# A change to a kernel

A Trainium2 kernel in raw Bass. Each change is traced through the code before it is run; then its result is given, and at the end why.

## The inputs

From the reference program:

~~~python
kernel_name = 'mk_xattn_ffn_d2_seqx_r4_1d46a8'
~~~

The reference program's inputs, by name, type and shape:

~~~text
x: float32 [2, 1024, 256]
ctx_1024: float32 [2, 77, 256]
fside_1x1xSxS2_0: float32 [1, 1, 1024, 77]
mask_BxSxS2_if1: int32 [2, 1024, 77]
L0_xattn_Wq: float32 [256, 256]
L0_xattn_Wk: float32 [256, 256]
L0_xattn_Wv: float32 [256, 256]
L0_xattn_Wo: float32 [256, 256]
L0_ffn_router_w: float32 [32, 256]
L0_ffn_router_bias: float32 [32]
L0_ffn_gate_w: float32 [32, 128, 256]
L0_ffn_up_w: float32 [32, 128, 256]
L0_ffn_down_w: float32 [32, 256, 128]
L0_ffn_sgate_w: float32 [512, 256]
L0_ffn_sup_w: float32 [512, 256]
L0_ffn_sdown_w: float32 [256, 512]
L1_xattn_Wq: float32 [256, 256]
L1_xattn_bq: float32 [256]
L1_xattn_Wk: float32 [256, 256]
L1_xattn_bk: float32 [256]
L1_xattn_Wv: float32 [256, 256]
L1_xattn_bv: float32 [256]
L1_xattn_Wo: float32 [256, 256]
L1_xattn_bo: float32 [256]
L1_ffn_gate_w: float32 [8, 256]
L1_ffn_gate_b: float32 [8]
L1_ffn_expert_bias: float32 [8]
L1_ffn_w1: float32 [8, 256, 1024]
L1_ffn_b1: float32 [8, 1024]
L1_ffn_w2: float32 [8, 1024, 256]
L1_ffn_b2: float32 [8, 256]
~~~

## The kernel

This version passes the check below. Parts that the changes do not touch are left out, as marked.

~~~python
from contextlib import ExitStack
import concourse.bass as bass
import numpy as np
from concourse import mybir
F32 = mybir.dt.float32
BF16 = mybir.dt.bfloat16
I32 = mybir.dt.int32
U32 = mybir.dt.uint32
ALU = mybir.AluOpType
ACT = mybir.ActivationFunctionType
AX = mybir.AxisListType
P = 128
B, S, D = 2, 1024, 256
S2 = 77
N = B * S
NT = N // P
# ... lines 17 to 21 left out
H, DH = 16, 16
HG = 4
NG = H // HG
PC = (H * S2 + P - 1) // P
LASTROWS = H * S2 - (PC - 1) * P
VC = DH + 1
E0, TOPK, F0 = 32, 4, 128
FS = 512
# ... lines 30 to 34 left out
TILES0 = (N * TOPK - E0) // P + E0
# ... lines 36 to 41 left out
HEAD0 = [P * c // S2 for c in range(PC)]
# ... lines 43 to 48 stand in the diff
def need(eng, sem, n):
    if not isinstance(n, int) or n > 0:
# ... lines 51 to 53 left out
def turns(tiles, v, n=4):
    return (tiles - v + n - 1) // n
def build(nc, A):
    ctx = ExitStack()
    with ctx:
        def sb(name, shape, dt=F32):
            return ctx.enter_context(nc.sbuf_tensor(name, shape, dt))
        def sem(name):
            return ctx.enter_context(nc.semaphore(name))
        def cut(region, at, shape, dt=F32):
            n = int(np.prod(shape))
            words = n if dt in (F32, I32, U32) else (n + 1) // 2
            v = region[:, at:at + words]
            if dt != F32:
                v = v.bitcast(dt)
            if len(shape) > 1:
                names = "abcd"[:len(shape)]
                v = v.rearrange(f"p ({' '.join(names)}) -> p {' '.join(names)}",
                                **dict(zip(names, shape)))
            return v, at + words
        v_rows = [nc.dram_tensor(f"v_rows{l}", (B, H * S2, DH), F32).ap() for l in range(2)]
        xn_d = [nc.dram_tensor(f"normed{l}", (N, D), F32).ap() for l in range(2)]
# ... lines 76 to 78 left out
        R2 = sb("R2", [P, E1 * FC1 * D])
        X = sb("X", [P, NT * D])
        U = sb("U", [P, UW])
        gu_w, _ = cut(R1, 0, (KC, E0, 2 * F0))
# ... lines 83 to 87 left out
        sgu_w, o = cut(R2, o, (KC, 2 * FS))
        sdown_w, o = cut(R2, o, (FS // P, D))
# ... lines 90 to 92 left out
        kbd, vbd, bias = [None, None], [None, None], [None, None]
        kbd[0], o = cut(R2, o, (B * KC, HG, S2))
        vbd[0], o = cut(R2, o, (B * PC, 3 * VC))
        bias[0], o = cut(R2, o, (TB, S2))
        assert o <= E1 * FC1 * D
        w2_w, _ = cut(R2, 0, (E1, FC1, D))
        x, _ = cut(X, 0, (NT, D))
# ... lines 100 to 104 left out
        bias[1], o = cut(U, o, (NT, S2))
        temp_at = o
# ... lines 107 to 110 left out
        yg, _ = cut(R1, 2 * KC * F1, (NYG * TOPK, D))
# ... lines 112 to 138 left out
        b2_b, _ = cut(R1, 2 * KC * F1 + NYG * TOPK * D, (E1, D))
# ... lines 140 to 150 left out
        hs = [None, None]
        o = temp_at
        hs[0], o = cut(U, o, (FS,))
        hs[1], o = cut(U, o, (FS,))
        th, o = cut(U, o, (FS,))
        hsT, o = cut(U, o, (FS // P, P))
# ... lines 157 to 175 left out
        ident = sb("ident", [P, P])
        tri = sb("tri", [P, P], BF16)
        ones16 = sb("ones16", [P, P], BF16)
        iota = sb("iota", [P, P])
        iota_e = iota[:, 0:E0]
        iota16 = sb("iota16", [P, P], BF16)
# ... lines 182 to 194 left out
        xT = sb("xT", [P, KC, P])
        xrT = sb("xrT", [P, KC, P])
# ... lines 197 to 206 left out
        m8 = [sb(f"m8_{i}", [P, 8]) for i in range(2)]
# ... lines 208 to 216 stand in the diff
        for i in range(4):
            if i == 3:
                at = o
            v, at = cut(R2, at, (TOPK, P), BF16)
            oh_row.append(v)
            v, at = cut(R2, at, (TOPK, 2, PLAN0), BF16)
            oh_tile.append(v)
        o = at
        tile_i, o = cut(R2, o, (NT * TOPK,), I32)
        row_i, o = cut(R2, o, (NT * TOPK,), I32)
# ... lines 227 to 236 stand in the diff
        er, o = cut(U, o, (NT,))
        rk = sb("rk", [P, NT * TOPK])[:, :]
# ... lines 239 to 242 left out
        idx_all = sb("idx_all", [P, PLAN0], I32)
# ... lines 244 to 249 left out
        plan_e = sb("plan_e", [1, PLAN0], I32)
        y0 += [xr[0][:, :], xr[1][:, :]]
# ... lines 252 to 258 stand in the diff
        phases = [0]
        def phase_barrier(eng, k):
            eng.drain().then_inc(phase_end, 1)
            eng.wait_ge(phase_end, 5 * k)
# ... lines 263 to 271 left out
        bias_in = [sem("bias0_in"), sem("bias1_in")]
# ... lines 273 to 288 left out
        AT, ATL = Sems("at"), [Sems(f"at{l}", gath=NYG) for l in range(2)]
        RT, RTL = Sems("rt", saved=2), [Sems("rt0"), Sems("rt1")]
        R0, R1S = RTL
        SH = Sems("sh", rows=4, gu_mm=2)
        EX = [Sems("ex0", gath=NXG, out=4), Sems("ex1", gath=4, gath3=2, out=4)]
        block = ctx.enter_context(nc.Block())
        place = [0]
# ... lines 296 to 307 left out
        def par(j, n=2):
            return (place[0] + j) % n
        def attention_steps(step, last=NT + 2):
# ... lines 311 to 325 stand in the diff
            steps(eng, step, -5, E1, PLAN1 - 8, TILES1 - 1, 4)
        def load_expert(eng, regs, i, v, ne):
            if isinstance(i, int) and i < E1 and ne == E1:
# ... lines 329 to 339 left out
        def on(t, j, tiles=NT):
            return not isinstance(t, int) or 0 <= t + j < tiles
# ... lines 342 to 358 left out
        def _(sp):
# ... lines 360 to 373 left out
            sp.dma_start(sgu_w, A["sgu"]).then_inc(shared_in, 16)
            sp.dma_start(sdown_w, A["sdown"]).then_inc(shared_in, 16)
            for name in ("Wk", "Wv", "Wq", "Wo"):
                sp.dma_start(attn_w[1][name], A[f"L1_{name}"]).then_inc(attn_in[1], 16)
# ... lines 378 to 384 stand in the diff
                e = bass.ds(k * EP, EP)
                save_rows(sp, 0, 2 * k, 0)
                sp.dma_start(gu_w[:, :, e, :], A["gu"][:, :, e, :]).then_inc(experts0_in, 16)
# ... lines 388 to 399 left out
            sp.dma_start(down_w[:, E0 - EP:, :], A["down"][:, E0 - EP:, :]).then_inc(experts0_in, 16)
            sp.wait_ge(RT["xt_mm"], NT)
            for u in range(2):
# ... lines 403 to 411 stand in the diff
                sp.wait_ge(EX[0]["y"], i + 1)
                sp.dma_start(y_d[bass.ds(i * P, P), :], y0[par(0, 4)]).then_inc(EX[0]["out"][par(0, 4)], 16)
# ... lines 414 to 420 stand in the diff
                             x[:, bass.ds(t, 1), :].rearrange("p a n -> p (a n)")).then_inc(RTL[1]["x_saved"], 16)
# ... lines 422 to 427 stand in the diff
                            sp.wait_ge(AT[(None, "q_mm", "pv_mm", "ot_mm")[g]], NT + t + (None, 5, 3, 3)[g])
                        if t < 2:
                            e = 4 * t + g
                            sp.dma_start(b2_b[:, e], A["b2"][:, e].partition_broadcast(P)).then_inc(b12_in, 16)
# ... lines 432 to 438 left out
            def first_weights(i):
                if on(i, 0, TILES1):
# ... lines 441 to 443 left out
                    need(sp, EX[1]["h_mm"], 2 * (i - 1))
# ... lines 445 to 451 stand in the diff
            tri_f = chosen[:, 0:2 * P // E0, :].rearrange("p t e -> p (t e)").bitcast(F32)
            pool.dma_start(tri_f, A["tri"]).then_inc(tri_in, 16)
            pool.wait_ge(tri_in, 16)
            nc.gpsimd.tensor_copy(tri[:, :], tri_f)
            def attention(l):
                T, TL = AT, ATL[l]
                def step(t):
# ... lines 459 to 493 left out
            pool.wait_ge(R0["idx_all"], 1)
            for i in range(TILES0):
# ... lines 496 to 502 stand in the diff
                pool.wait_ge(RT["saved"][u], 16 * NT)
            pool.wait_ge(R1S["x_saved"], 16 * NT)
            pool.wait_ge(R0["idx_all"], 2)
# ... lines 506 to 508 left out
            def rows(i):
# ... lines 510 to 518 left out
            for s in range(-4, TILES1):
# ... lines 520 to 523 left out
                if on(s, 0, TILES1):
# ... lines 525 to 531 stand in the diff
            act.wait_ge(kv_w_in, 32)
            act.dma_start(x[:, FIRST:, :], A["x"][:, FIRST:, :]).then_inc(x_rest_in, 16)
# ... lines 534 to 540 left out
            def attention(l):
# ... lines 542 to 557 left out
                def step(t):
# ... lines 559 to 562 left out
                    if on(t, 2):
# ... lines 564 to 569 stand in the diff
                        ins = exps(t, n, 0)
# ... lines 571 to 595 left out
                    if on(t, 0):
                        act.wait_ge(T["ot_mm"], n + 1)
                        act.activation(oT[:, :, :].rearrange("p c n -> p (c n)"), bank[7][:, 0:D],
                                       ACT.Copy).then_inc(T["ot"], 1)
# ... lines 600 to 608 stand in the diff
                T, n = AT, 2 * NT - 1
                act.wait_ge(T["pt_mm"], 3 * n + 2)
                act.activation(pT[:, 4:8, :].rearrange("p c n -> p (c n)"), bank[6][:, :], ACT.Copy).then_inc(T["pt"], 1)
# ... lines 612 to 615 left out
                act.activation(oT[:, :, :].rearrange("p c n -> p (c n)"), bank[7][:, 0:D], ACT.Copy).then_inc(T["ot"], 1)
                for m in (n, n + 1):
# ... lines 618 to 638 stand in the diff
                if on(s, 3, TILES0):
                    act.wait_ge(X0["xt_mm"], s + 4)
# ... lines 641 to 645 left out
                if on(s, 2, TILES0):
                    act.wait_ge(X0["h_mm"], s + 3)
                    need(act, X0["h"], s + 1)
                    act.activation(th0[u], bank[2 + u][:, 0:F0], ACT.Silu).then_inc(X0["th"], 1)
# ... lines 650 to 656 stand in the diff
            act.activation(list1, bank[0][:, 0:P], ACT.Copy).then_inc(R1S["listed"], 1)
            X1 = EX[1]
            def experts1(s):
# ... lines 660 to 666 left out
                if on(s, 1, TILES1):
# ... lines 668 to 670 left out
                    for c in range(FC1 // 2):
                        ins = act.activation(hT1[v][:, c, :], bank[1 + 2 * v][:, c * P:(c + 1) * P], ACT.Relu,
# ... lines 673 to 679 stand in the diff
        def _(pe):
            def keep_busy(n, b=7):
                for _ in range(n):
                    pe.matmul(bank[b][:, :], ones16[:, :], ones16[:, 0:1].to_broadcast([P, 512]), start=True, stop=True)
# ... lines 684 to 686 left out
            def kv_v_mm(l):
                K, W = KV, attn_w[l]
                if l == 0:
                    pe.wait_ge(kv_w_in, 32)
                else:
                    pe.wait_ge(attn_in[1], 16 * 6)
                for b in range(B):
                    for c in range(KC):
                        mm = pe.matmul(kv_v[l][b], ctxT[:, c, b * S2:(b + 1) * S2], W["Wv"][:, c, :],
                                       start=(c == 0), stop=(c == KC - 1))
                    mm.then_inc(K["v_mm"], 1)
            def kv_k_mm(l):
                K, W = KV, attn_w[l]
                if l == 1:
                    pe.wait_ge(K["v_sb"], 2 * B)
                for m in range(KC):
                    for c in range(KC):
                        mm = pe.matmul(kv_k[l][m], W["Wk"][:, c, m * P:(m + 1) * P], ctxT[:, c, :],
                                       start=(c == 0), stop=(c == KC - 1))
                    mm.then_inc(K["k_mm"], 1)
# ... lines 707 to 709 left out
            def attention(l):
# ... lines 711 to 748 left out
                def weigh(t, n):
# ... lines 750 to 752 left out
                    for c in range(PC):
                        if c in (0, 4, 8):
                            pe.wait_ge(T["pt"], 3 * n + c // 4 + 1)
                        rows = P if c < PC - 1 else LASTROWS
# ... lines 757 to 782 left out
                def step0(t):
# ... lines 784 to 804 left out
                    if on(t, 2):
                        if t == -2:
                            pe.wait_ge(KV["v_sb"], B)
                            pe.wait_ge(KV["k_bd"], B * KC)
# ... lines 809 to 815 stand in the diff
# ... lines 816 to 821 left out
# ... lines 822 to 828 stand in the diff
                    n, u = t + NT, par(0)
                    TL = ATL[1]
# ... lines 831 to 833 left out
                    if on(t, 2):
# ... lines 835 to 840 stand in the diff
                        pe.wait_ge(T["ot"], n)
                    if on(t, -3):
                        pe.wait_ge(TL["chosen"], t - 2)
# ... lines 844 to 866 left out
                    if on(t, -1):
                        pe.wait_ge(RT["xn"], n)
                        if on(t, 2):
# ... lines 870 to 877 stand in the diff
                def turned(c, dst):
                    rows = min(P, H * S2 - c * P)
                    return pe.transpose(dst[0:rows, :], sc[u][:, c * P:c * P + rows], ident[:, :])
                def pv(c):
                    rows = P if c < PC - 1 else LASTROWS
# ... lines 883 to 963 left out
            def ranks():
                dst = bank[7][:, :].rearrange("p (t e) -> p t e", t=NT)
                pe.wait_ge(RT["planned"], 1)
                pe.matmul(dst, tri[:, :], chosen[:, :, :], start=True, stop=True, skip_group_check=True)
                for t in range(NT - 1):
                    mm = pe.matmul(dst[:, t + 1:, :], ones16[:, :],
                                   chosen[:, t:t + 1, :].to_broadcast([P, NT - 1 - t, E0]),
# ... lines 971 to 977 stand in the diff
                                   stop=(t == NT - 1))
# ... lines 979 to 985 stand in the diff
# ... lines 986 to 1003 left out
            def pick_rows1():
# ... lines 1005 to 1067 stand in the diff
            pe_experts = [pe.alloc_register(f"pe_expert{i}") for i in range(8)]
            def experts0(s):
# ... lines 1070 to 1091 left out
                if on(s, 0, TILES0):
# ... lines 1093 to 1095 left out
                    pe.matmul(bank[6 + u][:, 0:D], hT0[u], down_w[:, bass.ds(e, 1), :].rearrange("p a n -> p (a n)"),
                              start=True, stop=True).then_inc(X0["dn_mm"], 1)
                if on(s, 5, PLAN0) and (s + 5) % 4 == 0 or s == -3:
# ... lines 1099 to 1113 stand in the diff
            X1 = EX[1]
            pe.wait_ge(w2_in, 16 * 4 * E1)
            def experts1(s):
# ... lines 1117 to 1137 left out
                if on(s, 0, TILES1):
# ... lines 1139 to 1142 left out
                    for c in range(FC1):
                        if c == 0:
                            pe.wait_ge(X1["h"], s + 1)
                        if c == FC1 // 2:
                            pe.wait_ge(X1["ht"], s + 1)
                        mm = pe.matmul(bank[6 + u][:, 0:D], hT1[u][:, c, :],
                                       w2_w[:, bass.ds(e, 1), c, :].rearrange("p a n -> p (a n)"),
# ... lines 1150 to 1156 stand in the diff
                return (t + j) % TB
# ... lines 1158 to 1170 left out
            def values_of_ctx1():
                K = KV
                dve.memset(vf, 0.0).then_inc(K["vf_zero"], 1)
                dve.wait_ge(attn_in[1], 16 * 6)
                dve.tensor_scalar(bq4[:, :], bqk[:, 0, :], DH ** -0.5, None, ALU.mult).then_inc(K["bq"], 1)
                for b in range(B):
                    dve.wait_ge(K["v_mm"], 2 * B)
                    dve.tensor_tensor(v_sb[0:S2, b, :], kv_v[1][b], bv_b[0:S2, :], ALU.add).then_inc(K["v_sb"], 1)
            def keys(l):
                K = KV
                dve.wait_ge(consts_in, 16 * CONSTS)
                for m in range(KC):
                    dve.wait_ge(K["k_mm"], 2 * KC if l else m + 1)
                    if m:
                        dve.wait_ge(K["k_bd"], B * (KC * l + m))
                    dve.tensor_scalar(k_sb, kv_k[l][m], bqk[:, 1, m:m + 1] if l else 0.0, None,
                                      ALU.add).then_inc(K["k_sb"], 1)
                    dve.wait_ge(K["k_sb"], KC * l + m + 1)
                    for b in range(B):
                        dve.tensor_tensor(kbd[l][:, b * KC + m],
                                          k_sb[:, b * S2:(b + 1) * S2].unsqueeze(1).to_broadcast([P, HG, S2]),
                                          mask_k[:, :].unsqueeze(2).to_broadcast([P, HG, S2]),
                                          ALU.mult).then_inc(K["k_bd"], 1)
            def values(l, lo, hi):
                K = KV
                dve.wait_ge(K["v_back"], 16 * 2 * B * (l + 1))
                for i in range(lo, hi):
                    c = i % PC
                    v4 = vbd[l][:, i, :].rearrange("p (j d) -> p j d", j=3)
                    dve.tensor_tensor(v4[:, :, 0:DH], vf[:, i:i + 1, :].to_broadcast([P, 3, DH]),
# ... lines 1201 to 1206 stand in the diff
                    dve.wait_ge(x_in, 16)
                if l == 1:
                    dve.wait_ge(bias_in[1], 16)
# ... lines 1210 to 1236 left out
                def step(t):
                    n = t + NT * l
                    ne, nk = (E0, E1)[l], (TOPK, 1)[l]
# ... lines 1240 to 1245 stand in the diff
                        values(0, 0, PC)
                    if l == 0 and isinstance(t, int) and t == 1:
# ... lines 1248 to 1253 left out
                        dve.tensor_tensor(ohr1, bank[7][:, RK1:RK1 + E1], oh1[par(-3)], ALU.mult).then_inc(TL["ohr"], 1)
# ... lines 1255 to 1293 left out
                    if l == 1 and on(t, -3):
                        dve.wait_ge(TL["rank"], t - 2)
                        dve.scalar_tensor_tensor(out=slot[:, bass.ds(t - 3, 1)], in0=ef[:, bass.ds(t - 3, 1)],
                                                 scalar=float(N), in1=rk[:, 0:1], op0=ALU.mult,
                                                 op1=ALU.add).then_inc(TL["slot"], 1)
# ... lines 1299 to 1304 stand in the diff
                                          ALU.is_equal).then_inc(TL["chosen"], 1)
# ... lines 1306 to 1353 left out
                    elif l == 1 and on(t, 4):
# ... lines 1355 to 1363 stand in the diff
                T, TL, n = AT, ATL[1], 2 * NT - 1
# ... lines 1365 to 1369 left out
                    dve.tensor_tensor(ohr1, bank[b][:, RK:RK + E1], oh1[k % 2], ALU.mult).then_inc(TL["ohr"], 1)
# ... lines 1371 to 1385 left out
                    dve.tensor_copy(ef[:, k:k + 1], i8[k % 2][:, 0:1]).then_inc(RT["ef"], 1)
# ... lines 1387 to 1486 left out
                dve.tensor_tensor(first1, first1, own_e, ALU.mult).then_inc(plan, 1)
                dve.wait_ge(plan, 2)
# ... lines 1489 to 1508 stand in the diff
                dve.wait_ge(planned, m + 1)
# ... lines 1510 to 1517 left out
            def plan0():
                planned = RT["planned"]
                dve.wait_ge(RT["c_mm"], 1)
                tile_counts(E0, bank[7][:, 0:E0], 0)
                dve.tensor_tensor(later[:, :], part_id[:, :].to_broadcast([P, E0]), end[:, :],
                                  ALU.is_ge).then_inc(planned, 1)
                dve.wait_ge(planned, 5)
                dve.tensor_reduce(past, later[:, :], AX.X, ALU.add).then_inc(planned, 1)
                dve.tensor_tensor(first_tile[:, :], end[:, :], cntf[:, :], ALU.subtract).then_inc(R0["chain"], 1)
                dve.wait_ge(planned, 6)
# ... lines 1528 to 1553 stand in the diff
                dve.wait_ge(R0["split"], 2)
                need(dve, R0["placed_mm"], t - 3)
                for j in range(TOPK):
                    a = t * TOPK + j
                    dve.tensor_scalar(oh_row[t % 4][:, j, :], iota16[:, :], row_f[:, a:a + 1], None, ALU.is_equal)
                    dve.tensor_scalar(oh_tile[t % 4][:, j, 0, :], iota16[:, 0:PLAN0], tile_f[:, a:a + 1],
                                      part_id[:, 0:1], ALU.is_equal, ALU.mult)
                    ins = dve.tensor_scalar(oh_tile[t % 4][:, j, 1, :], iota16[:, 0:PLAN0], tile_f[:, a:a + 1],
                                            float(P * t), ALU.is_equal, ALU.mult)
                ins.then_inc(R0["one_hot"], 1)
# ... lines 1564 to 1570 stand in the diff
                split = R0["split"]
                dve.wait_ge(ATL[1]["slot"], hi)
                dve.tensor_scalar(hi_i[:, lo:hi], slot[:, lo:hi], P.bit_length() - 1, None,
# ... lines 1574 to 1604 left out
            def weights():
                w3 = wgt[:, :].rearrange("p (t j) -> p t j", t=NT)
                dve.wait_ge(RTL[0]["exp"], 1)
                dve.tensor_reduce(es, w3, AX.X, ALU.add).then_inc(RTL[0]["weighing"], 1)
                dve.wait_ge(RTL[0]["weighing"], 1)
# ... lines 1610 to 1649 stand in the diff
                if isinstance(s, int) and s == 0:
                    dve.wait_ge(bias_in[1], 16)
                    dve.tensor_scalar(bias[1], bias[1].bitcast(I32), 0.0, MASKED, ALU.is_equal,
# ... lines 1653 to 1655 left out
                if on(s, 2, TILES0):
                    dve.wait_ge(X0["th"], s + 3)
                    dve.tensor_tensor(h0[u], th0[u], bank[2 + u][:, F0:2 * F0], ALU.mult).then_inc(X0["h"], 1)
                if on(s, 0, TILES0):
                    dve.wait_ge(X0["dn_mm"], s + 1)
# ... lines 1661 to 1667 stand in the diff
            rows1()
            X1 = EX[1]
# ... lines 1670 to 1672 left out
            def experts1(s):
# ... lines 1674 to 1688 left out
                if on(s, 0, TILES1):
# ... lines 1690 to 1692 left out
                    dve.tensor_tensor(y1[u], bank[6 + u][:, 0:D], b2_b[:, bass.ds(e, 1), :].rearrange("p a n -> p (a n)"),
                                      ALU.add).then_inc(X1["y"], 1)
                    dve.wait_ge(X1["y"], s + 1)
# ... lines 1696 to 1702 stand in the diff
    return {
        "ident": np.eye(P, dtype=np.float32),
# ... lines 1705 to 1709 left out
        "iota": np.tile(np.arange(P, dtype=np.float32), (P, 1)),
# ... lines 1711 to 1752 left out
~~~

## The check

Each version is built for the chip and then run in the instruction-level simulator with its race detector on. The run must end, and the outputs must be finite and agree with the reference within bounds. A version can fail by a data race, a semaphore race, a deadlock, NaN or inf, wrong values, a read of memory that it has not written, or a refusal by the build. The simulator fills memory that was never written with NaN and refuses most reads of bytes that still belong to an earlier tile.

## Change 1, to the kernel above

~~~diff
--- before.py
+++ after.py
@@ -43,6 +43,7 @@
 UW = 11600
 NXG = 6
 NYG = 4
+ND = 12
 NOH = NT
 TEMP_END = 9276
 VF_BACK = 632
@@ -208,9 +209,8 @@
         i8 = [sb(f"i8_{i}", [P, 8], U32) for i in range(2)]
         ef = sb("ef", [P, NT * TOPK])
         at_r2 = E0 * D + KC * 2 * FS + FS // P * D
-        oh, o = cut(R2, at_r2, (NT * TOPK, E0), BF16)
-        ohr, o = cut(R2, o, (NT * TOPK, E0))
-        pair, _ = cut(R2, o - NT * TOPK * E0, (2, NT, E0))
+        oh, _ = cut(U, temp_at - NT * S2, (NT * TOPK, E0), BF16)
+        ohr, o = cut(R2, at_r2, (NT * TOPK, E0))
         place_of, o = cut(R2, o, (NT, E0))
         oh_row, oh_tile = [], []
         at = o - NT * E0 - NT * TOPK * E0
@@ -227,10 +227,21 @@
         tile_f, o = cut(R2, o, (NT * TOPK,))
         row_f, o = cut(R2, o, (NT * TOPK,))
         assert o <= E1 * FC1 * D
+        o = at_r2
+        hsd = [None, None]
+        hsd[0], o = cut(R2, o, (FS,))
+        hsd[1], o = cut(R2, o, (FS,))
+        thd, o = cut(R2, o, (FS,))
+        hsTd, o = cut(R2, o, (FS // P, P))
+        rows_d = []
+        for i in range(NT - ND):
+            v, o = cut(R2, o, (D,))
+            rows_d.append(v)
         last16 = UW - 2 * E1
         oh1 = [cut(U, last16 + i * E1 // 2, (E1,), BF16)[0] for i in range(2)]
         ohr1 = cut(U, last16 + E1, (E1,))[0]
         chosen = sb("chosen", [P, NT, E0], BF16)
+        pairs = sb("pairs", [P, 2, 2, E0], BF16)
         before1 = chosen[:, :, :].rearrange("p t e -> p (t e)")
         o = temp_at + 4 * FS
         es, o = cut(U, o, (NT,))
@@ -252,7 +263,7 @@
         xg1 += [xn[0][:, :], xn[1][:, :]]
         rows_in = [xn[0][:, :], xn[1][:, :], xr[0][:, :], xr[1][:, :]]
         bank = [ctx.enter_context(nc.psum_tensor(f"bank{i}", [P, 512], F32)) for i in range(8)]
-        rows_T = [(bank[6], bank[5])[t] if t < 2 else bank[4] for t in range(NT)]
+        rows_T = [(bank[6], bank[5])[t] if t < 2 else bank[4] if t < ND else bank[7] for t in range(NT)]
         kv_v = [[bank[2 + b][0:S2, 0:D] for b in range(B)], [bank[7][0:S2, b * D:(b + 1) * D] for b in range(B)]]
         kv_k = [[bank[m][:, 0:B * S2] for m in range(KC)], [bank[7][:, m * B * S2:(m + 1) * B * S2] for m in range(KC)]]
         phase_end = sem("phase_end")
@@ -311,15 +322,14 @@
             for t in range(-5, last + 1):
                 place[0] = t % 2
                 step(t)
+        LATE = {-5: (ND - 2, ND - 1, ND), -3: (ND + 1,), -2: (ND + 2,)}
         def rows_asked(t):
             if t < -5:
                 return 0
             ahead = TOPK * (t + 6) if t < -1 else TOPK * 4 + (TOPK + 1) * (t + 2)
             return min(NT * TOPK, ahead, TOPK * (t + NYG + 4))
-        def shared_steps(step, first, last):
-            for t in range(first, last + 1):
-                place[0] = t % 4
-                step(t)
+        def has(t, lo, hi):
+            return lo <= t < hi
         def experts0_steps(eng, step):
             steps(eng, step, -6, 4, PLAN0 - 8, TILES0 - 1, 4)
         def experts1_steps(eng, step):
@@ -378,7 +388,6 @@
             sp.dma_start(b1T[:, :, :], A["b1"]).then_inc(b12_in, 16)
             sp.dma_start(bqk[:, :, :], A["bqk"]).then_inc(attn_in[1], 16)
             sp.dma_start(bv_b[0:S2, :], A["bv"].partition_broadcast(S2)).then_inc(attn_in[1], 16)
-            sp.dma_start(bias[1].bitcast(I32), A["mask1"]).then_inc(bias_in[1], 16)
             sp.dma_start(rw[1][:, :, :], A["rw1"]).then_inc(route_in[1], 16)
             sp.dma_start(rb[1][:, :, :], A["rb1"].partition_broadcast(P)).then_inc(route_in[1], 16)
             with sp.Fori(0, NT // 2 - 1) as k:
@@ -403,9 +412,14 @@
                 sp.wait_ge(RT["saved"][u], 16 * NT // 2)
             shared_rows(2)
             shared_rows(3)
-            for t in range(4, NT):
+            for t in range(4, ND):
                 sp.wait_ge(SH["xt_mm"], t - 3)
                 shared_rows(t)
+            sp.wait_ge(R0["idx_all"], 1)
+            sp.dma_start(bias[1].bitcast(I32), A["mask1"]).then_inc(bias_in[1], 16)
+            sp.wait_ge(SH["xt_mm"], ND)
+            for t in range(ND, NT):
+                sp.dma_start(rows_d[t - ND], xn_d[0][t * P:(t + 1) * P, :]).then_inc(SH["rows"][t % 4], 16)
             kv_values(sp, 1)
             sp.dma_start(bo_b, A["bo"].partition_broadcast(P)).then_inc(bo_in, 16)
             def store(i):
@@ -414,7 +428,6 @@
             steps(sp, store, 0, 0, PLAN0 - 4, TILES0 - 1, 4)
             for u in range(4):
                 sp.wait_ge(EX[0]["out"][u], 16 * turns(TILES0, u))
-            phase_barrier(sp, 1)
             def save_x3(t):
                 sp.wait_ge(AT["x"], NT + t + 1)
                 sp.dma_start(x3_d[bass.ds(t * P, P), :],
@@ -422,6 +435,8 @@
             for t in range(NT):
                 save_rows(sp, 1, t, t % 2)
                 save_x3(t)
+                if t == 2:
+                    sp.wait_ge(SH["x"], NT)
                 if t < E1 + 4:
                     for g in range(4):
                         if g:
@@ -445,7 +460,7 @@
                     sp.dma_start(w1_of[par(0)], A["w1"][:, :, bass.ds(e, 1), :].rearrange(
                         "p c a f -> p c (a f)")).then_inc(w1_in[par(0)], 16)
             steps(sp, first_weights, 2, E1 + 4, PLAN1 - 4, TILES1 - 1, 4)
-            phase_barrier(sp, 2)
+            phase_barrier(sp, 1)
         @block.gpsimd
         def _(pool):
             pool.memset(ones16[:, :], 1.0).then_inc(ones_set, 1)
@@ -496,7 +511,8 @@
                 need(pool, EX[0]["xt_mm"], i - NXG + 1)
                 pool.indirect_dma_start(xg0[i % NXG], None, xn_d[0], bass.IndirectOffsetOnAxis(idx_all[:, i:i + 1], 0)
                                         ).then_inc(EX[0]["gath"][i % NXG], 16)
-            phase_barrier(pool, 1)
+            for u in range(4):
+                pool.wait_ge(EX[0]["out"][u], 16 * turns(TILES0, u))
             attention(1)
             X1, last_row = EX[1], pool.snap(N - 1)
             for u in range(2):
@@ -525,7 +541,7 @@
                     results(s)
             for v in range(4):
                 pool.wait_ge(X1["out"][v], 16 * turns(TILES1, v))
-            phase_barrier(pool, 2)
+            phase_barrier(pool, 1)
         @block.scalar
         def _(act):
             act.dma_start(x[:, 0:FIRST, :], A["x"][:, 0:FIRST, :]).then_inc(x_in, 16)
@@ -564,6 +580,8 @@
                         act.wait_ge(T["xt_mm"], n + 3)
                         act.activation(xT[:, :, :].rearrange("p c n -> p (c n)"), bank[4][:, 0:D],
                                        ACT.Copy).then_inc(T["xt"], 1)
+                    if l == 1 and t == -2:
+                        shared(NT - 1, ND, NT)
                     if on(t, 0):
                         transposed(n, 1)
                     if l == 1 and on(t, 1):
@@ -600,9 +618,12 @@
                     if l == 1 and on(t, -1):
                         rows_to_route(n)
                 def step_and_shared(t):
-                    if l == 0 and isinstance(t, int) and t == NT:
-                        shared_steps(shared, -2, -1)
-                        place[0] = t % 2
+                    if l == 0 and t == NT:
+                        shared(-2, 0, ND)
+                        shared(-1, 0, ND)
+                    if l == 1 and t in LATE:
+                        for a in LATE[t]:
+                            shared(a, ND, NT)
                     step(t)
                 attention_steps(step_and_shared, (NT + 2, NT - 2)[l])
             def last_tile1():
@@ -618,21 +639,23 @@
                     act.wait_ge(RT["xt_mm"], m)
                     act.activation(xrT[:, :, :].rearrange("p c n -> p (c n)"), bank[4][:, 0:D],
                                    ACT.Copy).then_inc(RT["xt"], 1)
-            def shared(t):
-                if on(t, 1):
+            def shared(t, lo, hi):
+                th_, hsT_, xT_ = (th, hsT, xT) if lo == 0 else (thd, hsTd, xrT)
+                if has(t + 1, lo, hi):
                     act.wait_ge(SH["gu_mm"][0], t + 2)
                     need(act, SH["h"], t + 1)
-                    act.activation(th, bank[2 * par(1)][:, :], ACT.Silu).then_inc(SH["th"], 1)
-                if on(t, 0):
+                    act.activation(th_, bank[2 * ((t + 1) % 2)][:, :], ACT.Silu).then_inc(SH["th"], 1)
+                if has(t, lo, hi):
                     act.wait_ge(SH["ht_mm"], t + 1)
                     need(act, SH["dn_mm"], t)
-                    act.activation(hsT.rearrange("p c n -> p (c n)"), bank[5][:, :], ACT.Copy).then_inc(SH["ht"], 1)
-                if on(t, 2):
+                    act.activation(hsT_.rearrange("p c n -> p (c n)"), bank[5][:, :], ACT.Copy).then_inc(SH["ht"], 1)
+                if has(t + 2, lo, hi):
                     act.wait_ge(SH["xt_mm"], t + 3)
-                    act.activation(xT[:, :, :].rearrange("p c n -> p (c n)"), rows_T[t + 2][:, 0:D],
+                    act.activation(xT_[:, :, :].rearrange("p c n -> p (c n)"), rows_T[t + 2][:, 0:D],
                                    ACT.Copy).then_inc(SH["xt"], 1)
             attention(0)
-            shared_steps(shared, 0, NT - 1)
+            for t in range(ND):
+                shared(t, 0, ND)
             X0 = EX[0]
             def experts0(s):
                 u = par(0)
@@ -650,7 +673,6 @@
             experts0_steps(act, experts0)
             act.wait_ge(RT["below"], NT)
             act.activation(wgt[:, :], wgt[:, :], ACT.Exp).then_inc(R0["exp"], 1)
-            phase_barrier(act, 1)
             attention(1)
             last_tile1()
             act.wait_ge(R0["placed_mm"], 2 * NT)
@@ -673,7 +695,7 @@
                                              bias=b1_of[v][:, c:c + 1])
                     ins.then_inc(X1["h"], 1)
             experts1_steps(act, experts1)
-            phase_barrier(act, 2)
+            phase_barrier(act, 1)
         def batch(t, j):
             return (t + j) // TB
         @block.tensor
@@ -809,7 +831,7 @@
                         scores(t, n)
                     if on(t, -1):
                         if t == NT:
-                            shared(-1)
+                            shared(-1, 0, ND)
                         if t == NT - 1:
                             pe.wait_ge(T["copied"], 2 * NT)
                             keep_busy(4, 0)
@@ -822,7 +844,7 @@
                     if t == -1:
                         keep_busy(6)
                     if t == NT - 1:
-                        shared(-2)
+                        shared(-2, 0, ND)
                     if on(t, 0):
                         output_turned(n)
                 def step1(t):
@@ -835,6 +857,8 @@
                         if on(t, -2):
                             pe.wait_ge(RT["xt"], n - 1)
                         rows_turned(n, par(2))
+                    if t == -2:
+                        shared(NT - 1, ND, NT)
                     if on(t, 0):
                         transpose_p(n, u, 1)
                     if on(t, -1):
@@ -870,8 +894,13 @@
                             pe.wait_ge(T["q"], n + 3)
                         route_turned(par(-1))
                 step = (step0, step1)[l]
+                def step_and_shared(t):
+                    if l == 1 and t in LATE:
+                        for a in LATE[t]:
+                            shared(a, ND, NT)
+                    step(t)
                 pe.wait_ge(route_in[l], 32)
-                attention_steps(step, (NT + 2, NT - 2)[l])
+                attention_steps(step_and_shared, (NT + 2, NT - 2)[l])
             def last_tile1():
                 T, TL, W, n = AT, ATL[1], attn_w[1], 2 * NT - 1
                 u = (NT - 1) % 2
@@ -971,7 +1000,7 @@
                                    start=False, stop=True, skip_group_check=True)
                 mm.then_inc(R0["rk_mm"], 1)
             def counts0():
-                pe.wait_ge(R0["chosen"], 1)
+                pe.wait_ge(R0["chosen"], NT)
                 pe.wait_ge(AT["x"], NT)
                 for t in range(NT):
                     mm = pe.matmul(bank[7][:, 0:E0], ones16[:, :], chosen[:, t, :], start=(t == 0),
@@ -979,7 +1008,7 @@
                 mm.then_inc(RT["c_mm"], 1)
             def plan_experts0():
                 pe.wait_ge(RT["planned"], 7)
-                pe.wait_ge(R0["chain"], 5)
+                pe.wait_ge(R0["chain"], 2)
                 pe.transpose(bank[7][0:1, 0:PLAN0], tile_e[0:PLAN0, :], ident[0:PLAN0, 0:PLAN0]).then_inc(
                     RT["turned"], 1)
             def rows_of_tiles(t):
@@ -1005,63 +1034,66 @@
                 pe.wait_ge(R1S["listed"], 1)
                 pe.wait_ge(R1S["pick"], 1)
                 pe.matmul(bank[7][:, P:P + PLAN1], list1, pick1, start=True, stop=True).then_inc(R1S["picked"], 1)
-            def shared(t):
+            def shared(t, lo, hi):
                 u = t % 2
                 v = 1 - u
+                late = lo == ND
+                xT_, hs_, hsT_ = (xrT, hsd, hsTd) if late else (xT, hs, hsT)
                 if t == -2:
                     pe.wait_ge(shared_in, 32)
                 def hidden(a):
                     for c in range(KC):
-                        mm = pe.matmul(bank[2 * v + a][:, :], xT[:, c, :], sgu_w[:, c, a * FS:(a + 1) * FS],
+                        mm = pe.matmul(bank[2 * v + a][:, :], xT_[:, c, :], sgu_w[:, c, a * FS:(a + 1) * FS],
                                        start=(c == 0), stop=(c == KC - 1))
                     mm.then_inc(SH["gu_mm"][a], 1)
-                if on(t, 1):
+                if has(t + 1, lo, hi):
                     pe.wait_ge(SH["xt"], t + 2)
                     need(pe, SH["h"], t)
                     hidden(0)
-                if t == 2:
-                    counts0()
-                if t == 3:
-                    ranks()
-                if t == 4:
-                    plan_experts0()
-                if t == NT - 2:
-                    pe.wait_ge(R0["idx_all"], 1)
-                    kv_v_mm(1)
-                if t == NT - 1:
-                    kv_k_mm(1)
-                if on(t, 0):
+                if not late:
+                    if t == 0:
+                        counts0()
+                    if t == 1:
+                        ranks()
+                    if t == 2:
+                        plan_experts0()
+                    if t == ND - 2:
+                        pe.wait_ge(R0["idx_all"], 1)
+                        kv_v_mm(1)
+                    if t == ND - 1:
+                        kv_k_mm(1)
+                if has(t, lo, hi):
                     pe.wait_ge(SH["h"], t + 1)
                     need(pe, SH["ht"], t)
                     for c in range(FS // P):
-                        mm = pe.transpose(bank[5][:, c * P:(c + 1) * P], hs[u][:, c * P:(c + 1) * P], ident[:, :])
+                        mm = pe.transpose(bank[5][:, c * P:(c + 1) * P], hs_[u][:, c * P:(c + 1) * P], ident[:, :])
                     mm.then_inc(SH["ht_mm"], 1)
-                if on(t, 1):
+                if has(t + 1, lo, hi):
                     hidden(1)
-                if t == 6:
+                if t == 3:
                     rows_of_tiles(0)
-                if 6 <= t < 14:
-                    for a in range(2 * t - 11, min(NT, 2 * t - 9)):
+                if 4 <= t < 9:
+                    for a in range(3 * t - 11, 3 * t - 8):
                         rows_of_tiles(a)
-                if on(t, 2):
+                if has(t + 2, lo, hi):
                     pe.wait_ge(SH["rows"][(t + 2) % 4], landed(t + 2, 4))
                     need(pe, SH["xt"], t + 2)
                     if t == 0:
                         pe.wait_ge(RT["lg"], NT)
+                    src = rows_d[t + 2 - ND] if late else rows_in[(t + 2) % 4]
                     for c in range(KC):
-                        mm = pe.transpose(rows_T[t + 2][:, c * P:(c + 1) * P],
-                                          rows_in[(t + 2) % 4][:, c * P:(c + 1) * P], ident[:, :])
+                        mm = pe.transpose(rows_T[t + 2][:, c * P:(c + 1) * P], src[:, c * P:(c + 1) * P], ident[:, :])
                     mm.then_inc(SH["xt_mm"], 1)
-                if on(t, 0):
+                if has(t, lo, hi):
                     pe.wait_ge(SH["ht"], t + 1)
                     need(pe, SH["x"], t)
                     for c in range(FS // P):
-                        mm = pe.matmul(bank[6][:, 0:D], hsT[:, c, :], sdown_w[:, c, :], start=(c == 0),
+                        mm = pe.matmul(bank[6][:, 0:D], hsT_[:, c, :], sdown_w[:, c, :], start=(c == 0),
                                        stop=(c == FS // P - 1))
                     mm.then_inc(SH["dn_mm"], 1)
             attention(0)
-            for t in range(NT - 1):
-                shared(t)
+            for t in range(ND - 1):
+                shared(t, 0, ND)
             X0 = EX[0]
             pe.wait_ge(experts0_in, 16 * NT)
             pe.wait_ge(R0["plan_e"], 1)
@@ -1099,15 +1131,13 @@
                     first = 0 if s == -3 else s + 5
                     pe.reg_load(pe_experts[first % 8:first % 8 + 4], plan_e[0:1, first:first + 4])
             experts0(-3)
-            shared(NT - 1)
+            shared(ND - 1, 0, ND)
             for s in range(-2, TILES0):
                 if s == 0:
-                    pe.wait_ge(SH["x"], NT)
+                    pe.wait_ge(SH["x"], ND)
                     pe.wait_ge(KV["k_sb"], 2 * KC)
                 experts0(s)
-            phase_barrier(pe, 1)
-            pe.wait_ge(ATL[1]["gath"][0], 16 * TOPK)
-            keep_busy(18)
+            pe.wait_ge(X0["y"], TILES0)
             attention(1)
             last_tile1()
             keep_busy(16, 6)
@@ -1150,7 +1180,7 @@
                                        start=(c == 0), stop=(c == FC1 - 1))
                     mm.then_inc(X1["dn_mm"], 1)
             experts1_steps(pe, experts1)
-            phase_barrier(pe, 2)
+            phase_barrier(pe, 1)
         @block.vector
         def _(dve):
             def tile_in_batch(t, j):
@@ -1201,6 +1231,17 @@
                                       mask_v[:, c, :].unsqueeze(2).to_broadcast([P, 3, DH]), ALU.mult)
                     dve.tensor_copy(v4[:, :, DH:DH + 1], mask_v[:, c, :].unsqueeze(2)).then_inc(K["v_bd"], 1)
             dve.memset(vf, 0.0).then_inc(KV["vf_zero"], 1)
+            oh4 = oh.rearrange("p (t j) e -> p t j e", t=NT)
+            def chosen0(k):
+                two = pairs[:, k % 2]
+                dve.wait_ge(RT["ef"], k + 1)
+                dve.tensor_tensor(oh4[:, k], iota_e.unsqueeze(1).to_broadcast([P, TOPK, E0]),
+                                  ef[:, k * TOPK:(k + 1) * TOPK].unsqueeze(2).to_broadcast([P, TOPK, E0]),
+                                  ALU.is_equal).then_inc(R0["choice"], 1)
+                dve.wait_ge(R0["choice"], 2 * k + 1)
+                dve.tensor_tensor(two, oh4[:, k, 0:2, :], oh4[:, k, 2:4, :], ALU.add).then_inc(R0["choice"], 1)
+                dve.wait_ge(R0["choice"], 2 * k + 2)
+                dve.tensor_tensor(chosen[:, k, :], two[:, 0], two[:, 1], ALU.add).then_inc(R0["chosen"], 1)
             def attention(l):
                 T, TL = AT, ATL[l]
                 if l == 0:
@@ -1240,6 +1281,7 @@
                     w, m = par(-2), n - 1
                     if l == 0 and isinstance(t, int) and t == -2:
                         keys(0)
+                        dve.tensor_copy(iota16[:, :], iota[:, :])
                         dve.wait_ge(bias_in[0], 32)
                         dve.wait_ge(route_in[0], 32)
                     if l == 0 and isinstance(t, int) and t == -1:
@@ -1299,6 +1341,8 @@
                     if on(t, -2):
                         dve.wait_ge(RT["ix"], m)
                         dve.tensor_copy(ef[:, bass.ds((t - 2) * nk, nk)], i8[w][:, 0:nk]).then_inc(RT["ef"], 1)
+                    if l == 0 and on(t, -3):
+                        chosen0(t - 3)
                     if l == 1 and on(t, -2):
                         dve.wait_ge(RT["ef"], m)
                         dve.tensor_tensor(oh1[w], iota_e[:, 0:E1], ef[:, bass.ds(t - 2, 1)].to_broadcast([P, E1]),
@@ -1355,9 +1399,13 @@
                         for j in range(2):
                             combine(t + 4, j)
                 def step_and_shared(t):
-                    if l == 0 and isinstance(t, int) and t == NT + 1:
-                        shared_steps(shared_step, -1, -1)
-                        place[0] = t % 2
+                    if l == 0 and t == NT + 1:
+                        shared_step(-1, 0, ND)
+                    if l == 1 and t in LATE:
+                        for a in LATE[t]:
+                            shared_step(a, ND, NT)
+                    if l == 1 and t == -1:
+                        shared_step(NT - 1, ND, NT)
                     step(t)
                 attention_steps(step_and_shared, (NT + 2, NT - 2)[l])
             def last_tile1():
@@ -1489,20 +1537,6 @@
                 dve.tensor_reduce(own_first1, first1, AX.X, ALU.add).then_inc(plan, 1)
                 dve.wait_ge(plan, 3)
                 dve.tensor_scalar(pick1, tile_less, own_first1, None, ALU.is_equal).then_inc(R1S["pick"], 1)
-            oh4 = oh.rearrange("p (t j) e -> p t j e", t=NT)
-            def choices():
-                k_all = NT * TOPK
-                dve.tensor_copy(iota16[:, :], iota[:, :])
-                dve.wait_ge(RT["ef"], NT)
-                dve.tensor_tensor(oh, iota_e.unsqueeze(1).to_broadcast([P, k_all, E0]),
-                                  ef[:, :].unsqueeze(2).to_broadcast([P, k_all, E0]),
-                                  ALU.is_equal).then_inc(R0["chain"], 1)
-                dve.wait_ge(R0["chain"], 1)
-                for a in range(2):
-                    dve.tensor_tensor(pair[:, a], oh4[:, :, 2 * a, :], oh4[:, :, 2 * a + 1, :],
-                                      ALU.add).then_inc(R0["chain"], 1)
-                dve.wait_ge(R0["chain"], 3)
-                dve.tensor_tensor(chosen[:, :, :], pair[:, 0], pair[:, 1], ALU.add).then_inc(R0["chosen"], 1)
             def tile_counts(ne, counted, m):
                 planned = RT["planned"]
                 dve.tensor_scalar(cnt[:, 0:ne], counted, float(P - 1), None, ALU.add).then_inc(planned, 1)
@@ -1528,26 +1562,26 @@
                 dve.tensor_scalar(tile_e[:, :], past, float(E0 - 1), None, ALU.min).then_inc(planned, 1)
             def places0():
                 dve.wait_ge(R0["rk_mm"], 1)
-                dve.wait_ge(R0["chain"], 4)
+                dve.wait_ge(R0["chain"], 1)
                 dve.scalar_tensor_tensor(out=place_of, in0=first_tile[:, :].unsqueeze(1).to_broadcast([P, NT, E0]),
                                          scalar=float(P), in1=bank[7][:, :].rearrange("p (t e) -> p t e", t=NT),
                                          op0=ALU.mult, op1=ALU.add).then_inc(R0["chain"], 1)
-                dve.wait_ge(R0["chain"], 5)
+                dve.wait_ge(R0["chain"], 2)
                 dve.tensor_tensor(ohr.rearrange("p (t j) e -> p t j e", t=NT),
                                   place_of.unsqueeze(2).to_broadcast([P, NT, TOPK, E0]), oh4,
                                   ALU.mult).then_inc(R0["chain"], 1)
             def slots0():
                 dve.wait_ge(RT["turned"], 1)
                 dve.tensor_copy(plan_e[:, 0:PLAN0], bank[7][0:1, 0:PLAN0]).then_inc(R0["plan_e"], 1)
-                dve.wait_ge(R0["chain"], 6)
+                dve.wait_ge(R0["chain"], 3)
                 dve.tensor_reduce(rk, ohr, AX.X, ALU.add).then_inc(R0["chain"], 1)
-                dve.wait_ge(R0["chain"], 7)
+                dve.wait_ge(R0["chain"], 4)
                 dve.tensor_copy(slot[:, :], rk).then_inc(R0["chain"], 1)
-                dve.wait_ge(R0["chain"], 8)
+                dve.wait_ge(R0["chain"], 5)
                 dve.tensor_scalar(tile_i, slot[:, :], P.bit_length() - 1, None,
                                   ALU.logical_shift_right).then_inc(R0["chain"], 1)
                 dve.tensor_scalar(row_i, slot[:, :], P - 1, None, ALU.bitwise_and).then_inc(R0["chain"], 1)
-                dve.wait_ge(R0["chain"], 10)
+                dve.wait_ge(R0["chain"], 7)
                 dve.tensor_copy(tile_f, tile_i).then_inc(R0["split"], 1)
                 dve.tensor_copy(row_f, row_i).then_inc(R0["split"], 1)
             def tiles_of(t):
@@ -1564,7 +1598,7 @@
             def rows0():
                 dve.wait_ge(R0["placed_mm"], NT)
                 dve.tensor_copy(idx_tens[:, :], bank[7][:, PLAN0:2 * PLAN0]).then_inc(R0["chain"], 1)
-                dve.wait_ge(R0["chain"], 11)
+                dve.wait_ge(R0["chain"], 8)
                 dve.tensor_tensor(idx_all[:, :], bank[7][:, 0:PLAN0], idx_tens[:, :], ALU.add).then_inc(
                     R0["idx_all"], 1)
             def split1(lo, hi, m):
@@ -1610,40 +1644,45 @@
                 dve.reciprocal(er, es).then_inc(RTL[0]["weighing"], 1)
                 dve.wait_ge(RTL[0]["weighing"], 2)
                 dve.tensor_tensor(w3, w3, er.unsqueeze(2).to_broadcast([P, NT, TOPK]), ALU.mult)
-            def shared(t):
-                if on(t, 0):
+            def shared(t, lo, hi):
+                if has(t, lo, hi):
                     dve.wait_ge(SH["dn_mm"], t + 1)
                     xt_ = x[:, bass.ds(t, 1), :].rearrange("p a n -> p (a n)")
                     dve.tensor_tensor(xt_, bank[6][:, 0:D], xt_, ALU.add).then_inc(SH["x"], 1)
-            def shared_hidden(t):
-                u = par(1)
-                if on(t, 1):
+            def shared_hidden(t, lo, hi):
+                u = (t + 1) % 2
+                hs_, th_ = (hsd, thd) if lo == ND else (hs, th)
+                if has(t + 1, lo, hi):
                     dve.wait_ge(SH["th"], t + 2)
                     dve.wait_ge(SH["gu_mm"][1], t + 2)
-                    dve.tensor_tensor(hs[u], th, bank[2 * u + 1][:, :], ALU.mult).then_inc(SH["h"], 1)
-            def shared_step(t):
-                shared_hidden(t)
-                if t == 2:
-                    plan0()
-                if t == 3:
-                    places0()
-                if t == 4:
-                    slots0()
-                if 5 <= t < 13:
-                    tiles_of(2 * t - 9)
-                if t == 13:
-                    rows0()
-                shared(t)
-                if t == 0:
-                    choices()
-                if 4 <= t < 12:
-                    tiles_of(2 * t - 8)
-                if t == NT - 2:
-                    values_of_ctx1()
-                if t == NT - 1:
-                    keys(1)
+                    dve.tensor_tensor(hs_[u], th_, bank[2 * u + 1][:, :], ALU.mult).then_inc(SH["h"], 1)
+            def shared_step(t, lo, hi):
+                shared_hidden(t, lo, hi)
+                if lo == 0:
+                    if t == 0:
+                        plan0()
+                    if t == 1:
+                        places0()
+                    if t == 2:
+                        slots0()
+                    if 3 <= t < 8:
+                        tiles_of(3 * t - 8)
+                    if t == 8:
+                        rows0()
+                shared(t, lo, hi)
+                if lo == 0:
+                    if t == 2:
+                        tiles_of(0)
+                    if 3 <= t < 8:
+                        tiles_of(3 * t - 7)
+                        tiles_of(3 * t - 6)
+                    if t == ND - 2:
+                        values_of_ctx1()
+                    if t == ND - 1:
+                        keys(1)
             attention(0)
-            shared_steps(shared_step, 0, NT - 1)
+            for t in range(ND):
+                shared_step(t, 0, ND)
             X0 = EX[0]
             def experts0(s):
                 u = par(0)
@@ -1661,7 +1700,6 @@
                     need(dve, X0["out"][par(0, 4)], 16 * (s // 4))
                     dve.tensor_copy(y0[par(0, 4)], bank[6 + u][:, 0:D]).then_inc(X0["y"], 1)
             experts0_steps(dve, experts0)
-            phase_barrier(dve, 1)
             weights()
             attention(1)
             last_tile1()
@@ -1696,7 +1734,7 @@
                     dve.wait_ge(X1["gath3"][u], landed(s, 2))
                     dve.tensor_tensor(y1[u], y1[u], x3g[u], ALU.add).then_inc(X1["y2"], 1)
             experts1_steps(dve, experts1)
-            phase_barrier(dve, 2)
+            phase_barrier(dve, 1)
 def constants():
     p = np.arange(P)
     f = P * np.arange(PC)[None, :] + p[:, None]
~~~

### Trace

1. Hunks in order, facts only.
- `ND = 12`: shared-expert tiles split into 0..11 and 12..15.
- `oh` moves from R2 to U at `temp_at - NT * S2`; `ohr` and `place_of` now start at `at_r2`; `pair` goes.
- New R2 views from `at_r2`: `hsd`, `thd`, `hsTd`, `rows_d`; new buffer `pairs`.
- `rows_T` for tiles 12..15 becomes `bank[7]`.
- `LATE` and `has` replace `shared_steps`.
- SP: the `mask1` load moves behind `idx_all`; rows 12..15 go to `rows_d`; a wait on `SH["x"]` is added at t == 2.
- All engines lose `phase_barrier(…, 1)`; the last barrier becomes number 1. Pool waits on `EX[0]["out"]`, PE on `X0["y"]`.
- ACT, PE and DVE run tiles 12..15 inside `attention(1)`.
- PE and DVE planning steps are moved; `choices` becomes `chosen0` per tile; `R0["chain"]` is renumbered.

2. R2 sizes from `at_r2`, in words. `ohr` is 64·32 = 2048 and `place_of` 512, so `o` is 2560 and `at` returns to 0. TILES0 is 95, so with PLAN0 near 96 each `oh_row`/`oh_tile` pair takes 256 + 384 = 640, and three take 1920, inside `ohr`. The fourth lies after 2560. The late views take 4·512 + 4·256 = 3072. The old set ends near 3456 and is asserted, so the late set fits. `pairs` costs 256 bytes per partition; no total can be formed.

3. Does `oh` collide with `bias[1]`? `bias[1]` is 1232 words ending at `temp_at`; `oh` is 1024 words in the same place. The mask now arrives after `sp.wait_ge(R0["idx_all"], 1)`. The last reader of `oh` is `places0` on DVE, before `rows0` increments `idx_all`. DVE first uses the mask behind `bias_in[1]` at s == 0. Closed.

4. `chosen0(k)` runs at t = k + 3, for k = 0 (t = 3), k = 7 (t = 10) and k = 15 (t = 18, the last step). `ef` for tile k has been incremented to k + 1. `choice` goes to 2k + 1, then 2k + 2, and both are waited on. The shapes are [P,4,32], then [P,2,32], then [P,32]; values 0 to 4 are exact in bf16. `R0["chosen"]` reaches 16, which `counts0` awaits.

5. `chosen` also holds `tri_f` at the start. Pool's `tensor_copy(tri, tri_f)` has no increment, and DVE now writes `chosen[:, 0]` at t = 3 rather than after attention. Is the read ordered before this write? Pool does the copy before `attention(0)`, and any later increment on a Pool compute instruction seen by DVE orders it. The body of Pool's step is left out. This stays open on unseen lines, with no shown failure.

6. `chain` by hand: `first_tile` 1, `place_of` 2, `ohr` 3, `rk` 4, `slot` 5, `tile_i`/`row_i` 6 and 7, `idx_tens` 8. The waits 1, 2, 3, 4, 5, 7, 8 match, and `plan_experts0` waits for 2, after the bank 7 read. `iota16` is copied after `keys(0)`, which waits for the constants.

7. Do the compressed placements deadlock? DVE makes tile 0 at t = 2; at t = 3 tiles 1, 2, 3; at t = 5 tiles 7, 8, 9; at t = 7 tiles 13, 14, 15. PE consumes 0 at t = 3, then 1..3 at t = 4 and 13..15 at t = 8. At DVE t = 5, tile 7 needs `placed_mm` 4, given by PE t = 4. Tile 9 needs 6; PE t = 5 takes tiles 4..6 before its down matmul, which DVE has awaited. `rows0` at t = 8 needs 16, also before that matmul. PE's wait at t = 10 on `idx_all` then passes. No cycle.

8. `counts0` at t = 0 now precedes PE's `RT["lg"]` wait. It waits for `chosen` 16 and `AT["x"]` 16. DVE reaches 16 inside `attention(0)`, needing of PE only work issued earlier, `shared(-1)` included. Bank 7 goes from counts to ranks behind `planned`, to the transpose behind `chain` 2, to placement behind `one_hot`. Closed.

9. First group end: PE runs 0..10, `experts0(-3)`, then 11. 11 has the parity of the old 15, so banks 2u and 2u+1 are used alike. `kv_v_mm(1)` at 10 and `kv_k_mm(1)` at 11 pair with DVE at 10 and 11. The s == 0 wait is `SH["x"]` 12, which DVE reaches.

10. SP rows: 4..11 await `xt_mm` t − 3; 12..15 await `xt_mm` 12. Tile 12 shares its semaphore with 0, 4, 8, all consumed, so `landed(12, 4)` has only one DMA left to meet it. `rows_d` overwrites placement scratch, dead since `idx_all`.

11. Late group. t = −5: `shared(10)` transposes row 12 into bank 7; `shared(11)` does hidden 12 and row 13; `shared(12)` does hidden 13, down 12, row 14. t = −3: 13 does hidden 14 and row 15. t = −2: 14, and 15 mid-step. DVE runs 15 at t = −1. ACT's `xrT` copy for row t + 2 waits for `xt_mm`, issued after both hidden matmuls of the previous tile. Each DVE wait meets a PE increment, or ACT's `th` behind PE's `gu_mm`, issued before PE needs that DVE result, so there is no cycle.

12. Banks: before the late group PE waits for `X0["y"]` 95, so banks 6 and 7 have been read, and earlier banks through the h and dn chain. Bank 7 is released by `xt` 16 inside PE's `shared(14)`, ahead of output turning at t = 0. Banks 0..3 are released by `h` 16 in `shared(15)`, before scores at t = −2; bank 5 by `ht` 16.

13. Bank 6 after tile 15: DVE reads it at t = −1 and PE has no direct wait on `SH["x"]` 16. The printed later use is the turned probabilities at t = 0, which follow the exponentials. DVE's part between scores and exponentials is left out, so this closes only if that chain passes DVE's t = −1 step. No printed line shows an earlier write of bank 6.

14. Removed barrier: Pool's gathers into `yg` (over `gu_w`) and SP's `b2_b` loads follow all `out` counts, hence y, hence all expert matmuls. `xr` serves as `y0` slots; DVE rewrites it in layer 1 after combining gathers that follow `out`. ACT's printed tile work waits on PE. R2 is refilled with `w2_w`; the wait for `SH["x"]` 16 at t == 2 covers weights, `hsTd` and `rows_d`, given that the loads for t < 2 are `b2_b`. DVE gives 16 at t = −1, before SP's needs, so SP cannot stall it. Five engines reach barrier 5·1.

15. No certain fault was found. The riskiest new accesses are DVE's bank 6 read at t = −1 and the early `chosen` write; both lean on omitted chains. The riskiest printed reuse, R2, is closed by `sp.wait_ge(SH["x"], NT)`. The forecast is a pass, with a data race as the main alternative.

Verdict before the run: it passes the check (chance of passing: 75 in 100).

### Result

The version passed the check. It also gave the right result on a Trainium2 chip.

## Why change 1 passed

A near version failed with a semaphore race:

~~~text
SemaphoreRace: SP (I-165) increments semaphore 132:sh_rows2 from 48 to 64 and is not ordered after PE (I-4301)'s wait for it >= 48, which can be met by SP (I-158) (incremented it to 48) and also by this update: on hardware the wait may pass after either.
~~~

From that version to this one:

~~~diff
--- before.py
+++ after.py
@@ -418,4 +418,5 @@
             sp.wait_ge(R0["idx_all"], 1)
             sp.dma_start(bias[1].bitcast(I32), A["mask1"]).then_inc(bias_in[1], 16)
+            sp.wait_ge(SH["xt_mm"], ND)
             for t in range(ND, NT):
                 sp.dma_start(rows_d[t - ND], xn_d[0][t * P:(t + 1) * P, :]).then_inc(SH["rows"][t % 4], 16)
~~~

The place where it could most easily have broken is the row semaphores. `SH["rows"]` has four semaphores taken by `t % 4`, so tiles 2, 6, 10 and 14 share one and raise it to 16, 32, 48 and 64. Tile 14's load must not be able to meet PE's wait for tile 10 before tile 10's own load has landed.

The loop before it ends at `sp.wait_ge(SH["xt_mm"], t - 3)` with t = 11, thus 8 tiles transposed. `idx_all` reaches a little further. `rows0` needs all 16 `placed_mm`, the last of which PE issues at t = 8 before it transposes tile 10. That orders SP after tile 9, not after tile 10.

The near version had only these two waits. Its message names exactly that pair: SP raises `sh_rows2` from 48 to 64 while PE's wait for 48 may still be pending. The added `sp.wait_ge(SH["xt_mm"], ND)` needs 12 transposed tiles, so PE has passed its waits for tiles 8 to 11 before SP issues tiles 12 to 15.

The rule is the message's. The Trainium skill's DMA page gives the same danger: two DMAs in flight on one semaphore can fill the count before the earlier one has landed.

The trace in hindsight. Step 10 decided it: rows 12 to 15 wait for `xt_mm` 12, so the earlier users of each row semaphore are consumed. It worked the case of tile 12 only, whereas tile 14 is the one that the near run exposes.

Step 5 (no shown increment on Pool's `tri` copy) and step 13 (the bank 6 order) were left open on omitted lines. The pass shows that the checker found no race at either, and the chip gave the right result, though the closing lines are not printed. Step 12's first uses in layer 1 and step 14's reuse of R1, R2 and the `xr` slots also rest partly on left-out lines.

To carry over. When a loop of DMA loads onto rotating semaphores is split, check for each later load that the issuer has waited past the consumer's wait for the previous load on the same semaphore, or for the completion of the loads which that wait counts; a wait on some other result, such as `idx_all` here, may stop a tile or two short.
